# A change to a kernel

A Trainium2 kernel in raw Bass. Each change is traced through the code before it is run; then its result is given, and at the end why.

## The inputs

The reference program's inputs, by name, type and shape:

~~~text
dense_ctx: float32 [1024, 16]
ids: int32 [1024, 32]
tbl_0: float32 [1000, 16]
tbl_1: float32 [1250, 16]
tbl_2: float32 [1000, 16]
tbl_3: float32 [125000, 16]
tbl_4: float32 [1250, 16]
tbl_5: float32 [125000, 16]
tbl_6: float32 [1000, 16]
tbl_7: float32 [1250, 16]
tbl_8: float32 [1250, 16]
tbl_9: float32 [125000, 16]
tbl_10: float32 [12500, 16]
tbl_11: float32 [12500, 16]
tbl_12: float32 [125000, 16]
tbl_13: float32 [1250, 16]
tbl_14: float32 [125000, 16]
tbl_15: float32 [125000, 16]
tbl_16: float32 [12500, 16]
tbl_17: float32 [1250, 16]
tbl_18: float32 [1000, 16]
tbl_19: float32 [12500, 16]
tbl_20: float32 [12500, 16]
tbl_21: float32 [1250, 16]
tbl_22: float32 [1000, 16]
tbl_23: float32 [1250, 16]
tbl_24: float32 [1000, 16]
tbl_25: float32 [1250, 16]
tbl_26: float32 [1000, 16]
tbl_27: float32 [1250, 16]
tbl_28: float32 [12500, 16]
tbl_29: float32 [1250, 16]
tbl_30: float32 [1000, 16]
tbl_31: float32 [1250, 16]
W_top1: float32 [208, 512]
b_top1: float32 [512]
W_top2: float32 [512, 256]
b_top2: float32 [256]
W_top3: float32 [256, 1]
L0_rec_W0: float32 [32, 32, 64]
L0_rec_W1: float32 [32, 64, 64]
L0_rec_W2: float32 [32, 64, 64]
~~~

## The kernel

This version passes the check below. Parts that the changes do not touch are left out, as marked.

~~~python
from contextlib import ExitStack
import numpy as np
import concourse.bass as bass
from concourse import mybir
F32 = mybir.dt.float32
I32 = mybir.dt.int32
BF16 = mybir.dt.bfloat16
ALU = mybir.AluOpType
ACT = mybir.ActivationFunctionType
AX_X = mybir.AxisListType.X
B, M, D = 1024, 32, 16
H = 64
P = 128
NT = B // P
SIDES, BLOCKS, ROWS = 2, 2, 32
COLS = ROWS * D
WIDE = BLOCKS * COLS
TILES = M * H // P
TILES0 = 16 * M // P
F1, F2 = 512, 256
NCTX = 16
PARTS = 3
K3 = H + NCTX
A, Bs = 0, 1
QUADS, Q = 4, 32
SLOTS = M // QUADS
TURNS = 2
V, W, X = range(3)
ROTATIONS = np.array([[1, 2, 3, 4], [6, 9, 11, 14], [12, 13, 15, 16]])
GROUPS = 16
PER_GROUP = P // GROUPS
X_ROWS = M + M // 2
PITCH = B * D + 1088
E_SHIFT = (2, 3)
LAYER0 = ((0, 0, 0), (1, 0, 1), (2, 1, 2), (3, 1, 1))
LAYER0_FIRST = ((0, 0, 0), (2, 1, 2), (1, 0, 1), (3, 1, 1))
X0_GROUPS = 3
WRAP = SLOTS
PHASES = [(0, 0, A), (0, 1, A), (0, 0, Bs), (0, 2, A), (0, 1, Bs)]
for _i in range(NT):
    PHASES += [(_i, 2, A)] if _i > 0 else []
    PHASES += [(_i + 1, 0, A)] if _i + 1 < NT else []
    PHASES += [(_i, 2, Bs)]
    if _i + 1 < NT:
        PHASES += [(_i + 1, 0, Bs), (_i + 1, 1, A), (_i + 1, 1, Bs)]
NUMBER = {ph: n for n, ph in enumerate(PHASES)}
def pool_share(i, layer, side):
    if layer == 0:
        return 0
    if i == 0:
        return 4
    if i == NT - 1 or (i == NT - 2 and layer == 2):
        return 5
    return {(1, A): 4, (1, Bs): 4, (2, A): 3, (2, Bs): 2}[layer, side]
POOL_AT = {0: (), 2: (5, 10), 3: (4, 8, 11), 4: (3, 6, 9, 11), 5: (2, 4, 6, 8, 10)}
LATE_AT = (5, 7, 9, 11)
def tile_of(turn, slot):
    return turn * SLOTS + slot % 2 * (SLOTS // 2) + slot // 2
def steps_of(i, layer, side):
    if layer == 0:
        return [("dve", tile, bank, sb) for tile, bank, sb in (LAYER0_FIRST if (i, side) == (0, A) else LAYER0)]
    share = pool_share(i, layer, side)
    dve = [("dve", tile_of(turn, s), turn, s) for turn in range(TURNS)
           for s in range(SLOTS - share if turn == 0 else SLOTS)]
    pool = [("pool", tile_of(0, s), 0, s) for s in range(SLOTS - share, SLOTS)]
    out = []
    for k, step in enumerate(dve):
        at = POOL_AT[share] if (i, layer) != (0, 1) or side else LATE_AT
        while pool and at[share - len(pool)] == k:
            out.append(pool.pop(0))
        out.append(step)
    return out
STEPS = [steps_of(*ph) for ph in PHASES]
STEP_ENDS = np.cumsum([len(s) for s in STEPS]).tolist()
DVE_STEPS = [(n, k) for n, s in enumerate(STEPS) for k, step in enumerate(s) if step[0] == "dve"]
POOL_STEPS = [(n, k) for n, s in enumerate(STEPS) for k, step in enumerate(s) if step[0] == "pool"]
DVE_COUNT = {nk: c + 1 for c, nk in enumerate(DVE_STEPS)}
POOL_COUNT = {nk: c + 1 for c, nk in enumerate(POOL_STEPS)}
def step_count(n, k):
    return STEP_ENDS[n] - len(STEPS[n]) + k + 1
def last_use(n, bank):
    return max(DVE_COUNT[n, k] for k, step in enumerate(STEPS[n]) if step[0] == "dve" and step[2] == bank)
def slot_users(i, side, slot, who, count):
    return max([count[n, k] for layer in (1, 2) for n in [NUMBER[i, layer, side]]
                for k, step in enumerate(STEPS[n]) if step[0] == who and step[3] == slot], default=0)
RING, POOL_RING, ACCS, OUTS = 6, 4, 3, 2
IN_PHASE = {(0, 1, A): 4, (0, 2, A): 6, (0, 1, Bs): 6, (0, 2, Bs): 6, (1, 1, A): 5, (1, 1, Bs): 5}
EARLY = 20
def later_gathers():
    queue = [(j, m) for j in range(2, NT) for m in range(M)]
    out = {}
    at = 0
    for i, layer, side in PHASES:
        count = {0: 0, 1: (M - EARLY) // 2, 2: EARLY // 2}[layer]
        count = IN_PHASE.get((i, layer, side), 0 if i == 0 else count)
        out[i, layer, side] = queue[at:at + count]
        at += count
    return out
LATER = later_gathers()
SUM_ROWS = [(layer, side) for layer in range(3) for side in range(SIDES)]
LAST_IN3 = Bs * BLOCKS * ROWS
SUMS = {}
for _n, _ph in enumerate(PHASES[:-1]):
    SUMS.setdefault(next(m for m in range(_n + 1, len(PHASES)) if PHASES[m][1]), []).append(_ph)
def sums_after(n, k):
    at = {1: (8,), 2: (7, 9)}[len(SUMS[n])] if n in SUMS else ()
    return [SUMS[n][at.index(k)]] if k in at else []
SUMMED = [ph for n in sorted(SUMS) for ph in SUMS[n]] + [PHASES[-1]]
H1_AT, H2_AT, Y_AT = (1, Bs, 12), (2, A, 6), (2, A, 13)
PICKED = (((0, 2), (6, 24)), ((18, 22, 26, 30),), ((4, 8), (1,)), ((7, 17, 27),), ((13, 21, 29),), ((23, 25), (31,)))
PICKS = [(0, g) for g in range(6)] + [(1, g) for g in range(4)]
LINES, PER_LINE = 125, (8, 10)
MOST = max(PER_LINE)
WHOLE = 1.5 * 2 ** 23
SPREAD_AT = (0, 1, 2, 3, 0, 1, 4, 4, 4, 4)
ACC_AT = (0, 1, 2, 0, 1, 2, 1, 2, 1, 2)
HOTS = 3
PICKED_EVEN = 3
def earlier_user(banks, q):
    return max([k + 1 for k in range(q) if banks[k] == banks[q]], default=0)
ALL_PICKED = sorted(m for group in PICKED for run in group for m in run)
GATHERED = [[m for m in range(M) if m not in [t for j, g in PICKS if j == i for run in PICKED[g] for t in run]]
            for i in range(NT)]
FIRST_GATHERS = [[m for m in GATHERED[0] if m % 2 == odd] for odd in range(2)]
FIRST_SAVES = 4
W0_LOADS = 12
LOADED_BY_ACT = (0, 2, 18, 22, 4, 8, 7, 13, 23, 25)
N_TOP_LOADS = 6
TURNED = ((0, 0, A),)
def build(nc, ids, ctx_t, tables, sel, ident, w0a, w0b, w0d, w1, w2, wt1, bt1, wt2, bt2, wt3, out):
    with ExitStack() as stack:
        def sb(name, shape, dt=F32):
            return stack.enter_context(nc.sbuf_tensor(name, shape, dt))
        def sem(name):
            return stack.enter_context(nc.semaphore(name))
        w0_sb = sb("w0_sb", [P, TILES0, H])
        w0d_sb = sb("w0d_sb", [P, H])
        w1_sb = sb("w1_sb", [P, TILES, H])
        w2_sb = sb("w2_sb", [P, TILES, H])
        wt1_sb = sb("wt1_sb", [P, 2, F1])
# ... lines 141 to 144 left out
        idx = sb("idx", [P, NT, M], I32)
        emb = sb("emb", [P, 2, M, D])
        x0rep = sb("x0rep", [P, X0_GROUPS, SLOTS, WIDE])
        lay = sb("lay", [P, SIDES, len(E_SHIFT), WIDE])
        squares = sb("squares", [P, SIDES, WIDE])
        xk_copy = sb("xk_copy", [P, SIDES, WIDE])
        z = sb("z", [P, RING, WIDE])
        z_pool = sb("z_pool", [P, POOL_RING, WIDE])
        quotient = sb("quotient", [P, len(PER_LINE), M])
        line = sb("line", [P, 2, len(PER_LINE), M], BF16)
# ... lines 155 to 169 left out
        y_last = sb("y_last", [1, P])
        flat = x0rep[:, X0_GROUPS - 1].rearrange("p s c -> p (s c)")
        lines_end = len(ALL_PICKED) * MOST * D
        lines = flat[0:LINES, 0:lines_end].rearrange("p (t c) -> p t c", c=MOST * D)
# ... lines 174 to 176 left out
        def per_line(m):
            return tables[m].shape[0] // LINES
        def of_group(g):
            group = [m for run in PICKED[g] for m in run]
            n = per_line(group[0])
            return group, len(group), n, PER_LINE.index(n)
        w0a_sb, w0b_sb = [z[:, n, 0:TILES0 * H].rearrange("p (t k) -> p t k", t=TILES0) for n in range(2)]
        xk = stack.enter_context(nc.psum_tensor("xk", [P, TURNS, WIDE], F32))
        acc = stack.enter_context(nc.psum_tensor("acc", [P, ACCS, COLS], F32))
        top = stack.enter_context(nc.psum_tensor("top", [P, COLS], F32))
        def spread_bank(q):
            k = SPREAD_AT[q]
            return xk[:, k // 2, k % 2 * COLS:(k % 2 + 1) * COLS] if k < 4 else top
        w0ab_in = sem("w0ab_in")
        w0_summed = sem("w0_summed")
        w0_twice_in = sem("w0_twice_in")
        w1_wrap_in = sem("w1_wrap_in")
        w2_wrap_in = sem("w2_wrap_in")
        w0_in = sem("w0_in")
        w1_in = sem("w1_in")
        w2_in = sem("w2_in")
        top_in = sem("top_in")
        idx_first_in = sem("idx_first_in")
        idx_second_in = sem("idx_second_in")
        idx_in = sem("idx_in")
        gathered_first = [sem(f"gathered_first{g}") for g in range(len(FIRST_GATHERS))]
        gathered = [sem(f"gathered{e}") for e in range(2)]
        saved_first = sem("saved_first")
        x0_saved = [sem(f"x0_saved{e}") for e in range(2)]
        counted = sem("counted")
        constants = sem("constants")
        quotients = sem("quotients")
        lines_known = sem("lines_known")
        rests_known = sem("rests_known")
        lines_in = [sem(f"lines_in{g}") for g in range(len(PICKED))]
        spread = sem("spread")
        hot = sem("hot")
        masked = sem("masked")
        picked = sem("picked")
        cleared_out = sem("cleared_out")
        picked_out = sem("picked_out")
        w0d_in = sem("w0d_in")
        ctx_in = sem("ctx_in")
        lay_in = [[sem(f"lay_in{side}_{n}") for n in range(len(E_SHIFT))] for side in range(SIDES)]
        rows_turned = sem("rows_turned")
        rows_copied = sem("rows_copied")
        rows_in = [sem(f"rows_in{side}") for side in range(SIDES)]
        x0_in = [[sem(f"x0_in{g}_{s}") for s in range(SLOTS)] for g in range(X0_GROUPS)]
        squares_ready = sem("squares_ready")
        xk_copied = sem("xk_copied")
# ... lines 227 to 251 left out
        x0_rows = nc.dram_tensor("x0_rows", (X_ROWS, PITCH), F32)
        w0_twice = nc.dram_tensor("w0_twice", (P // M, 2, M * TILES0 * H), F32).ap()
        w1_wrap = nc.dram_tensor("w1_wrap", (P, WRAP, H), F32)
        w2_wrap = nc.dram_tensor("w2_wrap", (P, WRAP, H), F32)
        block = stack.enter_context(nc.Block())
        def lays_before(i, side):
            return sum((j, 0, side) not in TURNED for j in range(i + 1))
        def copied_before(n):
            return sum(PHASES[m][1] < 2 for m in range(n + 1))
        def load_w0(queue, lo, hi):
            here_by = [0 * ROTATIONS[V], 0 * ROTATIONS[W], ROTATIONS[V], 0 * ROTATIONS[X]]
            there_by = [ROTATIONS[V], ROTATIONS[W], ROTATIONS[W], ROTATIONS[X]]
            for t, q in [divmod(n, P // M) for n in range(lo, hi)]:
                shift = int(there_by[t][q] - here_by[t][q])
                r = (shift - 1) // 2
                first = 0 if shift % 2 == 0 else 1
                start = int(first - here_by[t][q]) % M
                rows = w0_twice[q].rearrange("n (r t k) -> (n r) t k", r=M, t=TILES0)[start:start + M, t, :]
                tiles = w0_sb[r::PER_GROUP, 0:TILES0:TILES0 - 1, :] if shift % 2 == 0 else w0_sb[r::PER_GROUP, 1:3, :]
                queue.dma_start(tiles, rows.rearrange("(g e) k -> g e k", e=2)).then_inc(w0_in, 16)
        def make_wrap(queue, wrap, src, done):
            for at, t in ((0, TILES - WRAP // 2), (WRAP // 2, 0)):
                queue.dma_start(bass.AP(wrap, at * H, [[WRAP * H, P], [1, WRAP // 2 * H]]),
                                src[:, t:t + WRAP // 2, :].rearrange("p t k -> p (t k)")).then_inc(done, 16)
        def load_lines(queue, by_act, g):
            for m in of_group(g)[0]:
                if (m in LOADED_BY_ACT) == by_act:
                    queue.dma_start(lines[:, ALL_PICKED.index(m), 0:per_line(m) * D],
                                    tables[m].rearrange("(p j) d -> p (j d)", p=LINES)).then_inc(lines_in[g], 16)
        @block.sync
        def _(sp):
            sp.dma_start(idx[:, 0, :], ids[0:P, :]).then_inc(idx_first_in, 16)
            load_lines(sp, False, 0)
            for dst, src in ((w0a_sb, w0a), (w0b_sb, w0b)):
                sp.dma_start(dst, src).then_inc(w0ab_in, 16)
            sp.dma_start(idx[:, 1, :], ids[P:2 * P, :]).then_inc(idx_second_in, 16)
            load_lines(sp, False, 1)
            sp.wait_ge(w0_summed, 2)
            for n in range(2):
                sp.dma_start(w0_twice[:, n, :].rearrange("q (r t k) -> q r t k", r=M, t=TILES0), w0a_sb).then_inc(w0_twice_in, 16)
            for g in range(2, len(PICKED)):
                load_lines(sp, False, g)
            make_wrap(sp, w1_wrap, w1, w1_wrap_in)
            sp.dma_start(idx[:, 2:NT, :], ids[2 * P:B, :].rearrange("(t p) m -> p t m", p=P)).then_inc(idx_in, 16)
            def save_x0(i, lo, hi, row, done):
                dst = bass.AP(x0_rows, row * PITCH + i * P * D, [[D, P], [PITCH, hi - lo], [1, D]])
                sp.dma_start(dst, emb[:, i % 2, lo:hi, :]).then_inc(done, 16)
            def columns(i, side):
                return (i * SIDES + side) * WIDE
            def load_lay(i, side, n):
                src = bass.AP(x0_rows, E_SHIFT[n] * PITCH + columns(i, side),
                              [[2 * PITCH, GROUPS], [2 * PITCH, PER_GROUP], [1, WIDE]])
                sp.dma_start(lay[:, side, n, :], src).then_inc(lay_in[side][n], 16)
            def load_rows(i, side):
                if i == 0:
                    sp.wait_ge(cleared, 1)
                sp.dma_start(squares[0:M, side, :],
                             bass.AP(x0_rows, columns(i, side), [[PITCH, M], [1, WIDE]])).then_inc(rows_in[side], 16)
            def load_x0(i, side, slot):
                g = (i * SIDES + side) % X0_GROUPS
                src = bass.AP(x0_rows, slot * PITCH + columns(i, side),
                              [[2 * PITCH, GROUPS], [0, PER_GROUP], [1, WIDE]])
                sp.dma_start(x0rep[:, g, slot, :], src).then_inc(x0_in[g][slot], 16)
            def load_side(i, side):
                if i > 0:
                    sp.wait_ge(step_done, STEP_ENDS[NUMBER[i - 1, 0, side]])
                load_rows(i, side)
                load_lay(i, side, 0)
                if i > 0:
                    load_lay(i, side, 1)
                for slot in range(SLOTS):
                    bi, bs = divmod(i * SIDES + side - X0_GROUPS, SIDES)
                    if bi >= 0:
                        sp.wait_ge(z_ready, slot_users(bi, bs, slot, "dve", DVE_COUNT))
                        used = slot_users(bi, bs, slot, "pool", POOL_COUNT)
                        if used:
                            sp.wait_ge(z_pool_ready, used)
                    load_x0(i, side, slot)
                    if slot == 1 and i == 0:
                        load_lay(i, side, 1)
            def save_first(odd):
                sp.wait_ge(gathered_first[odd], 16 * len(FIRST_GATHERS[odd]))
                sp.wait_ge(picked_out, PICKED_EVEN if odd == 0 else len(PICKED))
                for lo, hi, row in ((0, M, odd), (0, X_ROWS - M, M + odd)):
                    dst = bass.AP(x0_rows, row * PITCH, [[D, P], [2 * PITCH, (hi - lo) // 2], [1, D]])
                    sp.dma_start(dst, emb[:, 0, lo + odd:hi:2, :]).then_inc(saved_first, 16)
            save_first(0)
            sp.wait_ge(w0_twice_in, 32)
            load_w0(sp, W0_LOADS, W0_LOADS + 2)
            sp.wait_ge(saved_first, 32)
            for slot in range(0, SLOTS, 2):
                load_x0(0, A, slot)
            load_w0(sp, W0_LOADS + 2, TILES0 * P // M)
            save_first(1)
            sp.wait_ge(saved_first, 64)
            for slot in range(1, SLOTS, 2):
                load_x0(0, A, slot)
                if slot == 1:
                    load_rows(0, A)
            make_wrap(sp, w2_wrap, w2, w2_wrap_in)
            load_side(0, Bs)
            sp.dma_start(wt1_sb[:, 0, :], wt1[0:P, :]).then_inc(top_in, 16)
            sp.dma_start(wt1_sb[0:K3, 1, :], wt1[P:P + K3, :]).then_inc(top_in, 16)
            sp.dma_start(wt2_sb[:], wt2.rearrange("(t p) n -> p t n", p=P)).then_inc(top_in, 16)
            sp.dma_start(wt3_sb[:], wt3).then_inc(top_in, 16)
            sp.dma_start(bt1_sb[:], bt1).then_inc(top_in, 16)
            sp.dma_start(bt2_sb[:], bt2).then_inc(top_in, 16)
            for i in range(1, NT):
                turn = (i + 1) // 2
                sp.wait_ge(gathered[i % 2], 16 * sum(len(GATHERED[j]) for j in range(i, 0, -2)))
                if i == 1:
                    sp.wait_ge(picked_out, len(PICKS))
                save_x0(i, 0, M, 0, x0_saved[i % 2])
                save_x0(i, 0, X_ROWS - M, M, x0_saved[i % 2])
                sp.wait_ge(x0_saved[i % 2], 32 * turn)
                load_side(i, A)
                load_side(i, Bs)
                if i > 1:
                    sp.wait_ge(unit_taken, 3 * (i - 2) + 3)
# ... lines 371 to 380 left out
        def _(pool):
            def gather(i, m, landed):
                pool.indirect_dma_start(
                    out=emb[:, i % 2, m, :], out_offset=None, in_=tables[m],
                    in_offset=bass.IndirectOffsetOnAxis(ap=idx[:, i, m:m + 1], axis=0),
                ).then_inc(landed, 16)
            pool.iota(ident_f[:], [[1, P]], base=0, channel_multiplier=-1, allow_small_or_imprecise_dtypes=True
                      ).then_inc(counted, 1)
            pool.iota(count_p[:], [[0, 1]], base=0, channel_multiplier=1, allow_small_or_imprecise_dtypes=True
                      ).then_inc(counted, 1)
            pool.iota(count_j[:], [[1, MOST]], base=0, channel_multiplier=0, allow_small_or_imprecise_dtypes=True
                      ).then_inc(counted, 1)
            pool.iota(from_row[:].rearrange("p (g e) -> p g e", e=PER_GROUP), [[1, GROUPS], [1, PER_GROUP]],
                      base=E_SHIFT[0] // 2, channel_multiplier=-1, allow_small_or_imprecise_dtypes=True).then_inc(counted, 1)
            pool.wait_ge(idx_first_in, 16)
            for g, group in enumerate(FIRST_GATHERS):
                for m in group:
                    gather(0, m, gathered_first[g])
            pool.wait_ge(idx_second_in, 16)
            for m in GATHERED[1]:
                gather(1, m, gathered[1])
            def gather_later(j, m):
                if m == 0:
                    if j == 2:
                        pool.wait_ge(idx_in, 16)
                        pool.wait_ge(saved_first, 16 * FIRST_SAVES)
                    else:
                        pool.wait_ge(x0_saved[j % 2], 32 * ((j - 1) // 2))
                gather(j, m, gathered[j % 2])
            for n, (i, layer, side) in enumerate(PHASES):
                if layer == 0:
                    continue
                later = LATER[i, layer, side]
                mine = [k for k, step in enumerate(STEPS[n]) if step[0] == "pool"]
                done = 0
                for c, k in enumerate(mine):
                    more = -(-len(later) * (c + 1) // len(mine))
                    for j, m in later[done:more]:
                        gather_later(j, m)
                    done = more
                    slot = STEPS[n][k][3]
                    g = i * SIDES + side
                    pool.wait_ge(x0_in[g % X0_GROUPS][slot], 16 * (g // X0_GROUPS + 1))
                    pool.wait_ge(xk_copied, copied_before(NUMBER[i, layer - 1, side]))
                    count = POOL_COUNT[n, k]
                    if count > POOL_RING:
                        pool.wait_ge(step_done, step_count(*POOL_STEPS[count - 1 - POOL_RING]))
                    pool.tensor_mul(z_pool[:, (count - 1) % POOL_RING, :], x0rep[:, g % X0_GROUPS, slot, :],
                                    xk_copy[:, side, :]).then_inc(z_pool_ready, 1)
        @block.tensor
        def _(pe):
            halves = [slice(n * H, (n + 1) * H) for n in range(2)]
            def keep_busy(count, at):
                for n in range(2 * count):
                    pe.matmul(at[halves[n % 2], :], w1_sb[:, 0, :],
                              w1_sb[:, 0:COLS // H, :].rearrange("p t k -> p (t k)"), start=True, stop=True)
            def columns_of(m, half):
                return slice(m * P + half * H, m * P + (half + 1) * H)
            def make_h1(i):
                if i == 0:
# ... lines 441 to 451 left out
            def make_h2(i):
                pe.wait_ge(unit_taken, 3 * i + 1)
                for m in range(F2 // P):
                    for k in range(F1 // P):
                        for half in range(2):
                            last = pe.matmul(top[halves[half], m * P:(m + 1) * P], wt2_sb[:, k, columns_of(m, half)],
                                             h1[:, k, :], start=(k == 0), stop=(k == F1 // P - 1))
                last.then_inc(unit_ready, 1)
            def make_y(i):
                pe.wait_ge(unit_taken, 3 * i + 2)
                for k in range(F2 // P):
                    for half in range(2):
                        last = pe.matmul(top[halves[half], 0:1], h2[:, k, halves[half]], wt3_sb[:, k:k + 1],
                                         start=(k == 0), stop=(k == F2 // P - 1))
                last.then_inc(unit_ready, 1)
            def make_last():
# ... lines 468 to 484 left out
                for k in range(F1 // P):
                    if k % 2 == 0:
                        pe.wait_ge(last_h1_act, k // 2 + 1)
                    else:
                        pe.wait_ge(last_h1_dve, k // 2 + 1)
                    for m in range(F2 // P):
# ... lines 491 to 499 left out
            def spread_lines(q):
                i, g = PICKS[q]
                group, _, _, kind = of_group(g)
                pe.wait_ge(lines_known, i + 1)
                if earlier_user(SPREAD_AT, q):
                    pe.wait_ge(hot, earlier_user(SPREAD_AT, q))
                for t, m in enumerate(group):
                    op = pe.matmul(spread_bank(q)[0:LINES, t * P:(t + 1) * P],
                                   line[:, i, kind, m:m + 1].to_broadcast([P, LINES]), ident_b[:], start=True, stop=True)
                op.then_inc(spread, 1)
            def pick(q):
                _, g = PICKS[q]
                group, _, n, _ = of_group(g)
                pe.wait_ge(lines_in[g], 16 * len(group))
                pe.wait_ge(hot, q + 1)
                if earlier_user(ACC_AT, q):
                    pe.wait_ge(cleared_out, earlier_user(ACC_AT, q))
                for t, m in enumerate(group):
                    op = pe.matmul(acc[:, ACC_AT[q], t * n * D:(t + 1) * n * D], hots[:, q % HOTS, t * P:(t + 1) * P],
                                   lines[:, ALL_PICKED.index(m), 0:n * D], start=True, stop=True)
                op.then_inc(picked, 1)
            def turn_rows(odd):
                pe.wait_ge(gathered_first[odd], 16 * len(FIRST_GATHERS[odd]))
                pe.wait_ge(picked_out, PICKED_EVEN if odd == 0 else len(PICKED))
                if odd:
                    pe.wait_ge(rows_copied, 1)
                else:
                    pe.wait_ge(hot, 4)
                for d in range(D):
                    op = pe.matmul(xk[0:M // 2, 1, d * BLOCKS * ROWS:(d + 1) * BLOCKS * ROWS], emb[:, 0, odd:M:2, d], ident_f[:, 0:BLOCKS * ROWS],
                                   start=True, stop=True)
                op.then_inc(rows_turned, 1)
            def select_rows(layout):
                pe.wait_ge(rows_copied, layout + 1)
                if layout == 0:
                    pe.wait_ge(hot, 6)
                for c in range(BLOCKS):
                    for half in range(2):
                        op = pe.matmul(xk[halves[half], layout, c * COLS:(c + 1) * COLS], select[:, halves[half]],
                                       lay[0:M // 2, A, layout, c * COLS:(c + 1) * COLS], start=True, stop=True)
                op.then_inc(xk_ready[layout], 1)
# ... lines 541 to 565 left out
            for n, (i, layer, side) in enumerate(PHASES):
# ... lines 567 to 570 left out
                if n >= ACCS:
                    pe.wait_ge(acc_taken, n - ACCS + 1)
                else:
                    pe.wait_ge(cleared_out, max(q + 1 for q in range(len(PICKS)) if ACC_AT[q] == n))
                if n == 1:
                    pe.wait_ge(w1_in, 16 * 12)
                for k, (who, tile, _, _) in enumerate(STEPS[n]):
                    if i > 0 and (layer, side, k) == H1_AT:
                        make_h1(i - 1)
                    if i > 0 and (layer, side, k) == H2_AT:
                        make_h2(i - 1)
                    if i > 0 and (layer, side, k) == Y_AT:
                        make_y(i - 1)
                    if who == "pool":
                        src = z_pool[:, (POOL_COUNT[n, k] - 1) % POOL_RING, :]
                        pe.wait_ge(z_pool_ready, POOL_COUNT[n, k])
                    else:
                        src = z[:, (DVE_COUNT[n, k] - 1) % RING, :]
                        pe.wait_ge(z_ready, DVE_COUNT[n, k])
                    last = k == len(STEPS[n]) - 1
                    if layer == 0 and last:
                        pe.wait_ge(squares_ready, i * SIDES + side + 1)
                        for c in range(BLOCKS):
                            pe.matmul(bank[c * H:(c + 1) * H, :], w0d_sb[:],
                                      squares[:, side, c * COLS:(c + 1) * COLS],
                                      start=False, stop=False)
                    for c in range(BLOCKS):
                        mm = pe.matmul(bank[c * H:(c + 1) * H, :], w[:, tile, :], src[:, c * COLS:(c + 1) * COLS],
                                       start=(k == 0), stop=last)
                    mm.then_inc(step_done, 1)
            make_last()
        @block.scalar
        def _(act):
            def load_w(dst, src, tiles, done, pieces):
                half = SLOTS // 2
                for turn, lo, hi, h, t in pieces:
                    for odd in range(2):
                        at = turn * SLOTS + odd * half
                        rows = bass.AP(src, ((odd * H + h) * tiles + t) * H,
                                       [[(PER_GROUP * tiles + 1) * H, hi - lo], [tiles * H, PER_GROUP], [1, half * H]])
                        act.dma_start(dst[lo * PER_GROUP:hi * PER_GROUP, at:at + half, :].rearrange("p t k -> p (t k)"),
                                      rows).then_inc(done, 16)
            STRAIGHT = ((0, 0, 8, 0, 0), (0, 8, 12, 0, 8), (1, 0, 4, Q, 0), (1, 4, 12, 0, 4))
            WRAPPED = ((0, 12, 16, Q, 0), (1, 12, 16, 0, 0))
            def copy_rows(odd):
                act.wait_ge(rows_turned, odd + 1)
                act.activation(lay[0:M // 2, A, odd, :].rearrange("p (b d) -> p b d", d=D),
                               xk[0:M // 2, 1, :].rearrange("p (d b) -> p b d", d=D), ACT.Copy).then_inc(rows_copied, 1)
            for g in range(len(PICKED)):
                load_lines(act, True, g)
            act.wait_ge(cleared, 1)
            act.dma_start(w0d_sb[0:M, :], w0d).then_inc(w0d_in, 16)
            act.wait_ge(w0_twice_in, 32)
            load_w0(act, 0, 8)
            copy_rows(0)
            load_w0(act, 8, W0_LOADS)
            load_w(w1_sb, w1.tensor, TILES, w1_in, STRAIGHT[:2])
            copy_rows(1)
            load_w(w1_sb, w1.tensor, TILES, w1_in, STRAIGHT[2:])
            def square(i, side):
                act.wait_ge(rows_in[side], 16 * (i + 1))
                of_side = squares[0:M, side, :]
                act.activation(of_side, of_side, ACT.Square).then_inc(squares_ready, 1)
            square(0, A)
            act.wait_ge(w1_wrap_in, 32)
            load_w(w1_sb, w1_wrap, WRAP, w1_in, WRAPPED)
            def fill_first(n):
                if PHASES[n] in TURNED:
                    return
                i, layer, side = PHASES[n]
                if layer == 0 and n:
                    square(i, side)
                if n:
                    act.wait_ge(z_ready, last_use(n - 1, 0))
                if layer == 0:
                    act.wait_ge(lay_in[side][0], 16 * lays_before(i, side))
                    src = lay[:, side, 0, :]
                else:
                    act.wait_ge(xk_copied, copied_before(NUMBER[i, layer - 1, side]))
                    src = xk_copy[:, side, :]
                act.activation(xk[:, 0, :], src, ACT.Copy).then_inc(xk_ready[0], 1)
            def fill_first_at_once(n):
                i, layer, side = PHASES[n]
                bank = acc[:, (n - 1) % ACCS, :]
                act.wait_ge(step_done, STEP_ENDS[n - 1])
                for half in range(2):
                    op = act.activation(xk[half * H:(half + 1) * H, 0, 0:COLS], bank[0:H, :], ACT.Relu)
                op.then_inc(xk_ready[0], 1)
            def fill_second(n):
                if PHASES[n] in TURNED:
                    return
                i, layer, side = PHASES[n]
                if n:
                    act.wait_ge(z_ready, last_use(n - 1, 1))
                if layer == 0:
                    act.wait_ge(lay_in[side][1], 16 * lays_before(i, side))
                    act.activation(xk[:, 1, :], lay[:, side, 1, :], ACT.Copy).then_inc(xk_ready[1], 1)
                else:
                    act.wait_ge(xk_copied, copied_before(NUMBER[i, layer - 1, side]))
                    for q in range(QUADS):
# ... lines 671 to 689 left out
            def inputs(i, rows=range(len(SUM_ROWS))):
                if i > 0:
                    act.wait_ge(unit_ready, 3 * (i - 1) + 1)
                for row in rows:
                    layer, side = SUM_ROWS[row]
                    dst = in12[layer * H:(layer + 1) * H, :] if layer < 2 else in3[0:H, :]
                    act.wait_ge(reduced, SUMMED.index((i, layer, side)) + 1)
                    for c in range(BLOCKS):
                        at = (side * BLOCKS + c) * ROWS
                        op = act.activation(dst[:, at:at + ROWS], row_sums[c * H:(c + 1) * H, i % 2, row, :], ACT.Copy)
                if row == len(SUM_ROWS) - 1:
                    op.then_inc(inputs_in, 1)
                elif row == rows[-1]:
                    op.then_inc(last_in12, 1)
            def take_h1(i):
                if i == 0:
                    act.wait_ge(top_in, 16 * N_TOP_LOADS)
                act.wait_ge(unit_ready, 3 * i + 1)
                for m in range(F1 // P):
                    op = act.activation(h1[:, m, :], top[:, m * P:(m + 1) * P], ACT.Relu,
                                        bias=bt1_sb[:, m:m + 1])
                op.then_inc(unit_taken, 1)
            def take_h2(i):
                act.wait_ge(unit_ready, 3 * i + 2)
                for m in range(F2 // P):
                    op = act.activation(h2[:, m, :], top[:, m * P:(m + 1) * P], ACT.Relu,
                                        bias=bt2_sb[:, m:m + 1])
                op.then_inc(unit_taken, 1)
            def take_y(i):
                act.wait_ge(unit_ready, 3 * i + 3)
                if i > 0:
                    act.wait_ge(y_out, 16 * i)
                act.activation(y_sb[:], top[:, 0:1], ACT.Copy).then_inc(unit_taken, 1)
            taken = 0
            for n, (i, layer, side) in enumerate(PHASES):
                short = n > 0 and PHASES[n - 1][1] == 0
                before_top = PHASES[n - 1][0] - 1 if n > 0 and PHASES[n - 1][1:] == H2_AT[:2] else None
                if before_top == -1:
                    before_top = None
                before = n - 1 if not short else 0
                if layer:
                    before = max(before, NUMBER[i, layer - 1, side] + 1)
# ... lines 732 to 743 left out
                if n == 1:
                    act.wait_ge(x0_in[0][SLOTS - 1], 16)
                    load_w(w2_sb, w2.tensor, TILES, w2_in, STRAIGHT)
                    act.wait_ge(w2_wrap_in, 32)
                    load_w(w2_sb, w2_wrap, WRAP, w2_in, WRAPPED)
                    act.dma_start(in3[H:K3, :], ctx_t[:, 0:P]).then_inc(ctx_in, 16)
# ... lines 750 to 780 left out
        def _(dve):
            dve.memset(w0d_sb[:], 0.0)
            dve.memset(squares[:], 0.0).then_inc(cleared, 1)
            dve.wait_ge(counted, 4)
            for dst, src in ((ident_b, ident_f), (ident_f, ident_f), (select, from_row)):
                dve.tensor_single_scalar(dst[:], src[:], 0.0, ALU.is_equal).then_inc(constants, 1)
            dve.wait_ge(constants, 3)
            dve.scalar_tensor_tensor(select[:], from_row[:], float(GROUPS), select[:], ALU.is_equal, ALU.add
                                     ).then_inc(constants, 1)
            def split_ids(i):
                for kind, n in enumerate(PER_LINE):
                    op = dve.tensor_scalar(quotient[:, kind, :], idx[:, i, :], (n - 1) / 2, 1 / n, ALU.subtract, ALU.mult)
                op.then_inc(quotients, 1)
                dve.wait_ge(quotients, 2 * i + 1)
                dve.tensor_single_scalar(quotient[:], quotient[:], WHOLE, ALU.add).then_inc(quotients, 1)
                dve.wait_ge(quotients, 2 * i + 2)
                dve.tensor_single_scalar(line[:, i], quotient[:], WHOLE, ALU.subtract).then_inc(lines_known, 1)
                dve.wait_ge(lines_known, i + 1)
                for kind, n in enumerate(PER_LINE):
                    op = dve.scalar_tensor_tensor(rest[:, i, kind, :], line[:, i, kind, :], -float(n), idx[:, i, :],
                                                  ALU.mult, ALU.add)
                op.then_inc(rests_known, 1)
            def find_lines(q):
                _, count, _, _ = of_group(PICKS[q][1])
                dve.wait_ge(spread, q + 1)
                if q >= HOTS:
                    dve.wait_ge(picked, q - HOTS + 1)
                dve.tensor_scalar(hots[:, q % HOTS, 0:count * P], spread_bank(q)[0:LINES, 0:count * P],
                                  count_p[0:LINES, 0:1], None, ALU.is_equal).then_inc(hot, 1)
            def run_of(tile, m):
                return tile[:, m[0]:m[-1] + 1:m[1] - m[0] if len(m) > 1 else 1]
            def find_rows(q):
                i, g = PICKS[q]
                _, _, n, kind = of_group(g)
                dve.wait_ge(rests_known, i + 1)
                at = 0
                for run in PICKED[g]:
                    shape = [P, len(run), n]
                    op = dve.tensor_tensor(mask[:, q % 2, at * n:(at + len(run)) * n].rearrange("p (t j) -> p t j", j=n),
                                           run_of(rest[:, i, kind], run).unsqueeze(2).to_broadcast(shape),
                                           count_j[:, 0:n].unsqueeze(1).to_broadcast(shape), ALU.is_equal)
                    at += len(run)
                op.then_inc(masked, 1)
            def clear_others(q):
                _, count, n, _ = of_group(PICKS[q][1])
                dve.wait_ge(picked, q + 1)
                dve.wait_ge(masked, q + 1)
                wide = count * n * D
                dve.tensor_tensor(chosen[:, q % 2, 0:wide].rearrange("p (r d) -> p r d", d=D),
                                  acc[:, ACC_AT[q], 0:wide].rearrange("p (r d) -> p r d", d=D),
                                  mask[:, q % 2, 0:count * n].unsqueeze(2).to_broadcast([P, count * n, D]), ALU.mult
                                  ).then_inc(cleared_out, 1)
            def take_rows(q):
                i, g = PICKS[q]
                _, count, n, _ = of_group(g)
                dve.wait_ge(cleared_out, q + 1)
                rows = chosen[:, q % 2, 0:count * n * D].rearrange("p (t j d) -> p t d j", j=n, d=D)
                at = 0
                for run in PICKED[g]:
                    op = dve.tensor_reduce(run_of(emb[:, i], run), rows[:, at:at + len(run)], AX_X, ALU.add)
                    at += len(run)
                op.then_inc(picked_out, 1)
            def pick_rows(q):
                clear_others(q)
                if q + 1 < len(PICKS):
                    find_rows(q + 1)
                if q + 2 < len(PICKS):
                    find_lines(q + 2)
                take_rows(q)
            dve.wait_ge(idx_first_in, 16)
            split_ids(0)
            find_lines(0)
            find_rows(0)
            find_lines(1)
            dve.wait_ge(w0ab_in, 32)
            dve.tensor_add(w0a_sb[:, 0:TILES0 - 1, :], w0a_sb[:, 0:TILES0 - 1, :], w0b_sb[:, 0:TILES0 - 1, :]
                           ).then_inc(w0_summed, 1)
            last = P - M
            dve.tensor_add(w0a_sb[0:last, TILES0 - 1, :], w0a_sb[0:last, TILES0 - 1, :],
                           w0b_sb[0:last, TILES0 - 1, :]).then_inc(w0_summed, 1)
            for q in range(7):
                if q == 3:
                    dve.wait_ge(idx_second_in, 16)
                    split_ids(1)
                pick_rows(q)
            dve.wait_ge(w0_twice_in, 32)
            between = {1: 7, 2: 8, 4: 9}
            def sum_over_d(phase):
                i, layer, side = phase
                n = NUMBER[phase]
                dve.wait_ge(acc_taken, n + 1)
                dve.tensor_reduce(row_sums[:, i % 2, SUM_ROWS.index((layer, side)), :],
                                  layer_out[:, n % OUTS, :].rearrange("p (b d) -> p b d", d=D), AX_X, ALU.add
                                  ).then_inc(reduced, 1)
            for n, (i, layer, side) in enumerate(PHASES):
                g = i * SIDES + side
                filled = [False, False]
                if n == 1:
                    pick_rows(between[len(STEPS[0])])
                    dve.wait_ge(step_done, STEP_ENDS[0])
                    for half in range(2):
                        op = dve.tensor_single_scalar(xk[half * H:(half + 1) * H, 0, COLS:WIDE], acc[H:P, 0, :], 0.0, ALU.max)
                    op.then_inc(half_filled, 1)
                    dve.wait_ge(half_filled, 1)
                mine = [(k, step) for k, step in enumerate(STEPS[n]) if step[0] == "dve"]
                for c, (k, (_, _, bank, other)) in enumerate(mine):
                    count = DVE_COUNT[n, k]
                    if n == 0 and k in between:
                        pick_rows(between[k])
                    if count > RING:
                        dve.wait_ge(step_done, step_count(*DVE_STEPS[count - 1 - RING]))
                    if not filled[bank]:
                        dve.wait_ge(xk_ready[bank], n + 1)
                        filled[bank] = True
                    if layer < 2:
                        dve.wait_ge(x0_in[g % X0_GROUPS][other], 16 * (g // X0_GROUPS + 1))
                    src = x0rep[:, g % X0_GROUPS, other, :]
                    dve.tensor_mul(z[:, (count - 1) % RING, :], xk[:, bank, :], src).then_inc(z_ready, 1)
                    for phase in sums_after(n, c):
                        sum_over_d(phase)
            n = len(PHASES) - 1
            sums = row_sums[:, (NT - 1) % 2, len(SUM_ROWS) - 1, :]
            for half in range(2):
                dve.wait_ge(last_out, half + 1)
# ... lines 905 to 916 left out
def kernel(**inputs):
# ... lines 918 to 920 left out
    f = {k: np.asarray(v) for k, v in inputs.items()}
    row = np.arange(M)
    pick = np.zeros((M, TILES + 1 + len(ROTATIONS), P), np.float32)
    for p in range(P):
# ... lines 925 to 931 left out
    there_by = ROTATIONS[[V, W, W, X]]
    assert sorted((there_by - here_by).ravel()) == list(range(1, 17)) and (there_by - here_by)[-1, -1] == 16
    here = (row + here_by[:, :, None]) % M
    there = (row + there_by[:, :, None]) % M
    w0 = f["L0_rec_W0"]
    as_w0 = lambda w: np.ascontiguousarray(w.reshape(TILES0, P, H).transpose(1, 0, 2))
    as_w = lambda w: np.ascontiguousarray(w.reshape(TILES, P, H).transpose(1, 0, 2))
    arrays = {
# ... lines 940 to 945 left out
        "w0b": as_w0(w0[there, here]),
        "w0d": np.ascontiguousarray(w0[row, row]),
        "w1": as_w(f["L0_rec_W1"]),
        "w2": as_w(f["L0_rec_W2"]),
        "wt1": f["W_top1"],
        "bt1": np.ascontiguousarray(f["b_top1"].reshape(F1 // P, P).T),
# ... lines 952 to 956 left out
    ap = {n: nc.dram_tensor(n, a.shape, mybir.dt.from_np(a.dtype), kind="ExternalInput").ap()
          for n, a in arrays.items()}
    out = nc.dram_tensor("y", (NT, P), F32, kind="ExternalOutput").ap()
    build(nc, ap["ids"], ap["ctx_t"], [ap[f"tbl_{m}"] for m in range(M)], ap["sel"], ap["ident"], ap["w0a"],
          ap["w0b"], ap["w0d"], ap["w1"], ap["w2"], ap["wt1"], ap["bt1"], ap["wt2"], ap["bt2"], ap["wt3"], out)
    r = run_bass_kernel_spmd(nc, [arrays], core_ids=[0])
    return r.results[0]["y"].reshape(B, 1)
~~~

## The check

Each version is built for the chip and then run in the instruction-level simulator with its race detector on. The run must end, and the outputs must be finite and agree with the reference within bounds. A version can fail by a data race, a semaphore race, a deadlock, NaN or inf, wrong values, a read of memory that it has not written, or a refusal by the build. The simulator fills memory that was never written with NaN and refuses most reads of bytes that still belong to an earlier tile.

## Change 1, to the kernel above

~~~diff
--- before.py
+++ after.py
@@ -84,7 +84,7 @@
     return max([count[n, k] for layer in (1, 2) for n in [NUMBER[i, layer, side]]
                 for k, step in enumerate(STEPS[n]) if step[0] == who and step[3] == slot], default=0)
 RING, POOL_RING, ACCS, OUTS = 6, 4, 3, 2
-IN_PHASE = {(0, 1, A): 4, (0, 2, A): 6, (0, 1, Bs): 6, (0, 2, Bs): 6, (1, 1, A): 5, (1, 1, Bs): 5}
+IN_PHASE = {(0, 1, A): 0, (0, 2, A): 6, (0, 1, Bs): 6, (0, 2, Bs): 6, (1, 1, A): 7, (1, 1, Bs): 7}
 EARLY = 20
 def later_gathers():
     queue = [(j, m) for j in range(2, NT) for m in range(M)]
@@ -273,6 +273,19 @@
             for at, t in ((0, TILES - WRAP // 2), (WRAP // 2, 0)):
                 queue.dma_start(bass.AP(wrap, at * H, [[WRAP * H, P], [1, WRAP // 2 * H]]),
                                 src[:, t:t + WRAP // 2, :].rearrange("p t k -> p (t k)")).then_inc(done, 16)
+        def columns(i, side):
+            return (i * SIDES + side) * WIDE
+        def load_x0(queue, i, side, slot):
+            g = (i * SIDES + side) % X0_GROUPS
+            src = bass.AP(x0_rows, slot * PITCH + columns(i, side),
+                          [[2 * PITCH, GROUPS], [0, PER_GROUP], [1, WIDE]])
+            queue.dma_start(x0rep[:, g, slot, :], src).then_inc(x0_in[g][slot], 16)
+        def save_first(queue, odd):
+            queue.wait_ge(gathered_first[odd], 16 * len(FIRST_GATHERS[odd]))
+            queue.wait_ge(picked_out, PICKED_EVEN if odd == 0 else len(PICKED))
+            for lo, hi, row in ((0, M, odd), (0, X_ROWS - M, M + odd)):
+                dst = bass.AP(x0_rows, row * PITCH, [[D, P], [2 * PITCH, (hi - lo) // 2], [1, D]])
+                queue.dma_start(dst, emb[:, 0, lo + odd:hi:2, :]).then_inc(saved_first, 16)
         def load_lines(queue, by_act, g):
             for m in of_group(g)[0]:
                 if (m in LOADED_BY_ACT) == by_act:
@@ -296,8 +309,6 @@
             def save_x0(i, lo, hi, row, done):
                 dst = bass.AP(x0_rows, row * PITCH + i * P * D, [[D, P], [PITCH, hi - lo], [1, D]])
                 sp.dma_start(dst, emb[:, i % 2, lo:hi, :]).then_inc(done, 16)
-            def columns(i, side):
-                return (i * SIDES + side) * WIDE
             def load_lay(i, side, n):
                 src = bass.AP(x0_rows, E_SHIFT[n] * PITCH + columns(i, side),
                               [[2 * PITCH, GROUPS], [2 * PITCH, PER_GROUP], [1, WIDE]])
@@ -307,11 +318,6 @@
                     sp.wait_ge(cleared, 1)
                 sp.dma_start(squares[0:M, side, :],
                              bass.AP(x0_rows, columns(i, side), [[PITCH, M], [1, WIDE]])).then_inc(rows_in[side], 16)
-            def load_x0(i, side, slot):
-                g = (i * SIDES + side) % X0_GROUPS
-                src = bass.AP(x0_rows, slot * PITCH + columns(i, side),
-                              [[2 * PITCH, GROUPS], [0, PER_GROUP], [1, WIDE]])
-                sp.dma_start(x0rep[:, g, slot, :], src).then_inc(x0_in[g][slot], 16)
             def load_side(i, side):
                 if i > 0:
                     sp.wait_ge(step_done, STEP_ENDS[NUMBER[i - 1, 0, side]])
@@ -326,29 +332,20 @@
                         used = slot_users(bi, bs, slot, "pool", POOL_COUNT)
                         if used:
                             sp.wait_ge(z_pool_ready, used)
-                    load_x0(i, side, slot)
+                    load_x0(sp, i, side, slot)
                     if slot == 1 and i == 0:
                         load_lay(i, side, 1)
-            def save_first(odd):
-                sp.wait_ge(gathered_first[odd], 16 * len(FIRST_GATHERS[odd]))
-                sp.wait_ge(picked_out, PICKED_EVEN if odd == 0 else len(PICKED))
-                for lo, hi, row in ((0, M, odd), (0, X_ROWS - M, M + odd)):
-                    dst = bass.AP(x0_rows, row * PITCH, [[D, P], [2 * PITCH, (hi - lo) // 2], [1, D]])
-                    sp.dma_start(dst, emb[:, 0, lo + odd:hi:2, :]).then_inc(saved_first, 16)
-            save_first(0)
+            save_first(sp, 0)
             sp.wait_ge(w0_twice_in, 32)
             load_w0(sp, W0_LOADS, W0_LOADS + 2)
             sp.wait_ge(saved_first, 32)
-            for slot in range(0, SLOTS, 2):
-                load_x0(0, A, slot)
+            for slot in (0, 2, 4):
+                load_x0(sp, 0, A, slot)
             load_w0(sp, W0_LOADS + 2, TILES0 * P // M)
-            save_first(1)
             sp.wait_ge(saved_first, 64)
-            for slot in range(1, SLOTS, 2):
-                load_x0(0, A, slot)
-                if slot == 1:
-                    load_rows(0, A)
-            make_wrap(sp, w2_wrap, w2, w2_wrap_in)
+            load_rows(0, A)
+            for slot in (5, 6, 7):
+                load_x0(sp, 0, A, slot)
             load_side(0, Bs)
             sp.dma_start(wt1_sb[:, 0, :], wt1[0:P, :]).then_inc(top_in, 16)
             sp.dma_start(wt1_sb[0:K3, 1, :], wt1[P:P + K3, :]).then_inc(top_in, 16)
@@ -625,7 +622,11 @@
             copy_rows(0)
             load_w0(act, 8, W0_LOADS)
             load_w(w1_sb, w1.tensor, TILES, w1_in, STRAIGHT[:2])
+            save_first(act, 1)
             copy_rows(1)
+            act.wait_ge(saved_first, 64)
+            for slot in (1, 3):
+                load_x0(act, 0, A, slot)
             load_w(w1_sb, w1.tensor, TILES, w1_in, STRAIGHT[2:])
             def square(i, side):
                 act.wait_ge(rows_in[side], 16 * (i + 1))
@@ -634,6 +635,7 @@
             square(0, A)
             act.wait_ge(w1_wrap_in, 32)
             load_w(w1_sb, w1_wrap, WRAP, w1_in, WRAPPED)
+            make_wrap(act, w2_wrap, w2, w2_wrap_in)
             def fill_first(n):
                 if PHASES[n] in TURNED:
                     return
@@ -864,7 +866,7 @@
                     split_ids(1)
                 pick_rows(q)
             dve.wait_ge(w0_twice_in, 32)
-            between = {1: 7, 2: 8, 4: 9}
+            between = {(0, 1): 7, (1, 0): 8, (1, 4): 9}
             def sum_over_d(phase):
                 i, layer, side = phase
                 n = NUMBER[phase]
@@ -876,7 +878,7 @@
                 g = i * SIDES + side
                 filled = [False, False]
                 if n == 1:
-                    pick_rows(between[len(STEPS[0])])
+                    pick_rows(between[1, 0])
                     dve.wait_ge(step_done, STEP_ENDS[0])
                     for half in range(2):
                         op = dve.tensor_single_scalar(xk[half * H:(half + 1) * H, 0, COLS:WIDE], acc[H:P, 0, :], 0.0, ALU.max)
@@ -885,8 +887,8 @@
                 mine = [(k, step) for k, step in enumerate(STEPS[n]) if step[0] == "dve"]
                 for c, (k, (_, _, bank, other)) in enumerate(mine):
                     count = DVE_COUNT[n, k]
-                    if n == 0 and k in between:
-                        pick_rows(between[k])
+                    if (n, k) in between and (n, k) != (1, 0):
+                        pick_rows(between[n, k])
                     if count > RING:
                         dve.wait_ge(step_done, step_count(*DVE_STEPS[count - 1 - RING]))
                     if not filled[bank]:
~~~

### Trace

1. The diff, hunk by hunk.
 - `IN_PHASE`: moves four gathers of tile 2 from (0,1,A) into (1,1,A) and (1,1,Bs). It touches `LATER`, and through it `gathered[0]` and `emb[:, 0]`.
 - `columns`, `load_x0` and `save_first` move to `build` scope, the last two with a `queue` argument. They touch `x0_rows`, `x0rep`, `x0_in`, `saved_first`.
 - SP: loses `save_first(1)`, slots 1 and 3 of (0,A), and `make_wrap` of `w2_wrap`; slots 5, 6, 7 now come after `load_rows(0, A)`.
 - ACT: gains `save_first(act, 1)`, a wait on `saved_first` at 64, `load_x0` of slots 1 and 3, and the `w2_wrap` writes.
 - DVE: `between` is keyed by (phase, step). Pick 7 stays at (0,1), pick 8 goes to the head of phase 1, and pick 9 goes before step 4 of phase 1.

2. Gather counts. The old row is 4+6+6+6+5+5 = 32; the new one is 0+6+6+6+7+7 = 32. The phases run (0,1,A), (0,2,A), (0,1,Bs), (0,2,Bs), (1,1,A), (1,1,Bs), so tile 2 still ends at (1,1,Bs). In (0,1,A) `more` is -(-0·(c+1)//4) = 0, so nothing is issued. The first gather, (2,0), now falls in (0,2,A) and still passes `pool.wait_ge(saved_first, 16 * FIRST_SAVES)`, 64. That is the total of all four saves, so it does not matter which queue issued them. Closed.

3. Names and scope. `load_x0` uses `columns`, `x0_rows` and `x0_in`, all of `build` scope and bound before the engine bodies run. `load_side` calls `load_x0(sp, i, side, slot)`, and `load_lay` finds `columns` in the outer scope. The Trainium skill's DMA page gives plain copies to SP or ACT alike, so the ACT copies are legal.

4. Does `between` name only DVE steps? `STEPS[1]` is (0,1,A): share 4, `LATE_AT` = (5,7,9,11). DVE steps 0 to 4 come out first, then a pool step at index 5. Hence k = 4 is a DVE step and pick 9 is reached. Key (1,0) is excluded in the loop by `(n, k) != (1, 0)` and run once by `pick_rows(between[1, 0])`. The order stays 7, 8, 9.

5. Can the later picks deadlock PE? Phase 0 on PE waits `cleared_out` at 4; phase 1 uses `acc` bank 1 and waits 9; phase 2 uses bank 2 and waits 10. Pick 8 on DVE precedes `dve.wait_ge(step_done, STEP_ENDS[0])` and every multiply of phase 1, and PE's phase 0 does not need it. `pick(8)` needs `hot` 9 (from `pick_rows(6)`) and `cleared_out` 7. `pick(9)` needs `hot` 10 (from `pick_rows(7)`) and `cleared_out` 8. Neither needs DVE's pick 8 or 9. Where PE issues these two is in left-out lines; the printed step loop of the phase holds none. No cycle is seen.

6. Do the later picks collide? `clear_others(9)` reads `acc` bank 2 while PE writes bank 1 in phase 1; bank 2 is held by `cleared_out` 10. The `lines` live in `x0rep` group 2, first overwritten by `load_side(1, A)`, after `sp.wait_ge(picked_out, len(PICKS))`, 10. `take_rows(9)` writes `emb[:, 1]`, saved after the same wait. All three places are held.

7. The split (0,A) loads. SP loads 0, 2, 4, 5, 6, 7 and ACT loads 1, 3: eight slots, each once. Each `x0_in[0][slot]` gets 16. The next use of group 0 is (1,Bs), whose load waits for `z_ready` of the users, and those waited for 16. Slots 5 to 7 and `load_rows` follow SP's wait at 64, and ACT's slots follow its own wait at 64. These reads of odd rows are ordered after all four saves.

8. The `w2_wrap` move. ACT issues two writes, +32, before the loop whose n == 1 branch waits `w2_wrap_in` at 32. ACT's earlier `square(0, A)` waits for `rows_in[0]`, which SP raises after `saved_first` 64, and ACT has already issued its saves by then. No cycle.

9. The semaphore `saved_first`. Before the change SP issued `save_first(0)` (+32), waited 32, and only afterwards issued `save_first(1)` (+32). Only the even saves could meet the wait at 32. Now the odd saves are issued by ACT. Question: what holds ACT's increments until SP's `sp.wait_ge(saved_first, 32)` has passed?

10. ACT's waits before `save_first(act, 1)`: `cleared` 1, `w0_twice_in` 32, `rows_turned` 1 through `copy_rows(0)`, `gathered_first[1]`, `picked_out` 6. None is `saved_first`. The chains behind them:
 - `rows_turned` 1 comes from `turn_rows(0)`, which waits `gathered_first[0]`, `picked_out` 3 and `hot` 4. It reads the same `emb` data as the save and does not wait for the save.
 - `w0_twice_in` comes from SP DMAs issued before the saves.
 - `picked_out` 6 comes from DVE with picks 3 to 5, whose lines were loaded by DMAs issued earlier; DVE's printed waits there name no `saved_first`.
 - `gathered_first[1]` comes from gathers that Pool issues with no wait on the saves.

11. So SP may have issued the two even saves, with neither or one landed, when ACT issues the two odd ones. Four DMAs, each adding up to 16, then feed one counter, and the value 32 can be one even save plus one odd save, or both odd ones. The Trainium skill's DMA page warns of this arithmetic: two DMAs in flight sharing a semaphore can let the wait pass before the awaited one has landed, and DMAs of different issuers run on the same engines without order. Semaphore value 32 no longer identifies `save_first(0)`.

12. What the wait guards: `load_x0(sp, 0, A, slot)` for slots 0, 2, 4 reads even rows of `x0_rows`, written by the even saves. With a mixed 32, those rows may be stale or unwritten, so a data race is the consequence. The cause is the wait itself. Timing likely favours the even saves, since odd ones need `picked_out` 6 against 3, but timing is not an edge.

13. Could a left-out line order it? The ACT lines before the save are printed in full, as is SP up to that wait. PE lines before `turn_rows(0)` are partly left out; no printed line suggests a `saved_first` wait there.

14. Weighing. Gathers, picks, slot split and the wrap move hold. The wait at 32 on `saved_first` is now fed by two unordered queues; a detector that checks increments against waits should report it on any schedule, whereas stale rows would need unlucky timing. The forecast is a semaphore race, with a data race on `x0_rows` as its second face.

Verdict before the run: it fails with a semaphore race (chance of passing: 13 in 100).

### Result

The version failed with a semaphore race.

~~~text
SemaphoreRace: Activation (I-3993) increments semaphore 116:saved_first from 32 to 48 and is not ordered after SP (I-80)'s wait for it >= 32, which can be met by SP (I-74) (incremented it to 16), SP (I-75) (incremented it to 32) and also by SP (I-75) (incremented it to 32) and this update: on hardware the wait may pass after either.
~~~

## Trying a fix

Steps 9 to 11 of the trace found this fault. SP's I-74 and I-75 are the even saves that bring `saved_first` to 32; Activation's I-3993 is an odd save. A repair must order it after the increments SP's wait counts: ACT waits for 32 first.

~~~diff
--- before.py
+++ after.py
@@ -623,4 +623,5 @@
             load_w0(act, 8, W0_LOADS)
             load_w(w1_sb, w1.tensor, TILES, w1_in, STRAIGHT[:2])
+            act.wait_ge(saved_first, 32)
             save_first(act, 1)
             copy_rows(1)
~~~

At the new wait ACT has issued no odd save, so only SP's two even saves can supply 32; the odd increments then follow everything SP's wait counts. The total stays 64 for SP, ACT and Pool. The even saves need `gathered_first[0]` and `picked_out` 3, neither behind ACT's later work, so no cycle is visible. The remaining risk is a fault hidden so far, likely around the delayed picks 8 and 9, whose PE placement is left out. Chance of passing: 84 in 100.

The patched version passed the check.

The run confirms that the added wait removes the semaphore race and that no hidden fault, deadlock included, shows in the simulator; the patched version was not run on a chip. The try's "must" is too strict: odd increments ordered after SP's wait itself would also be safe, and so would a separate semaphore. The patch cures the fault: ACT, with all it issues afterwards, is held until both even saves have landed. The odd saves again come after the even ones, as they did before change 1. A semaphore per parity, with the waits on SP, ACT and Pool split, would let them overlap.

## Why change 1 failed

For a wait for at least a count, an increment that the wait did not count is safe when it is ordered after the wait or after the increments that the wait counted. The message applies this rule. Before the change, SP issued `save_first(1)` after its own `sp.wait_ge(saved_first, 32)`, so program order gave the first kind of order; the added ACT wait gives the second.

A chip can be harmed by the unpatched change: `load_x0` for slots 0, 2 and 4 could read even rows of `x0_rows` not yet written. That outcome is not run.

The trace in hindsight. Steps 9 to 11 decided it, and they hold. Step 13 rested partly on left-out PE lines; the message settles that nothing there orders the odd increments after SP's wait at 32. The stale read in steps 12 and 14 has the same cause, and the patched version closes it. The patch adds one ACT wait and leaves the rest of change 1 as it was, so the pass supports steps 2 to 8 in the simulator, as parts of one version and not each alone; it does not settle them for a chip.

To carry over. When some DMAs that increment a shared semaphore move to another issuing engine, check each wait below the final total: program order on the old engine may have been all that kept later increments from meeting it.
